# Masked cross-attention, then a routed mixture-of-experts feed-forward

A Trainium2 kernel in raw Bass, and a series of changes to it. Each change is traced through the code, then its result is given.

The kernel runs `attention` over `NG` = 8 groups of 512 tokens and then `feed_forward`, with the activations held in `x_res` in SBUF throughout. In attention the tensor engine builds queries, keys, values and masked scores whose per-head maximum the vector engine takes, recomputes the scores with that maximum subtracted, and multiplies the exponentials by value blocks `vb` whose extra column of ones yields the softmax denominator. Most operands are kept as a rounded high part and a remainder, such as `p_hi` and `p_lo`, to recover precision. The scalar engine makes most of the high parts and the exponentials, the vector engine the remainders, reductions and quotients, gpsimd most of the initial memsets, the inverse standard deviations and the output bias, and the sync engine issues the loads. Each engine runs its own program, and within each `nc.Block()` only explicit semaphore counts order one engine's work against another's.

## The inputs

The reference program's inputs, by name, type and shape:

~~~text
x: float32 [4, 1024, 256]
ctx_1024: float32 [4, 77, 256]
mask_Bx1xSxS2_bk1: bool [4, 1, 1024, 77]
L0_xattn_wq: float32 [256, 256]
L0_xattn_bq: float32 [256]
L0_xattn_wk: float32 [256, 256]
L0_xattn_bk: float32 [256]
L0_xattn_wv: float32 [256, 256]
L0_xattn_bv: float32 [256]
L0_xattn_wo: float32 [256, 256]
L0_xattn_bo: float32 [256]
L0_ffn_router: float32 [256, 8]
L0_ffn_experts_gate: float32 [8, 256, 128]
L0_ffn_experts_up: float32 [8, 256, 128]
L0_ffn_experts_down: float32 [8, 128, 256]
L0_ffn_shared_gate: float32 [256, 256]
L0_ffn_shared_up: float32 [256, 256]
L0_ffn_shared_down: float32 [256, 256]
~~~

## The kernel

This version passes the check below. Parts that the changes do not touch are left out, as marked.

~~~python
from contextlib import ExitStack
import numpy as np
import concourse.bass as bass
from concourse import mybir
F32 = mybir.dt.float32
F32R = mybir.dt.float32r
BF16 = mybir.dt.bfloat16
F16 = mybir.dt.float16
U8 = mybir.dt.uint8
ALU = mybir.AluOpType
ACT = mybir.ActivationFunctionType
AX = mybir.AxisListType
B, S, D = 4, 1024, 256
KEYS, HEADS, HD = 77, 16, 16
E, DE, DS = 8, 128, 256
P = 128
C = D // P
HC = HEADS // C
GT = 512
TG = GT // P
NG = B * S // GT
NT = B * S // P
HK = HC * KEYS
NJ = (HK + P - 1) // P
VW = HD + 1
MASKED = -(2.0 ** 120)
EPS = 1e-5
MROW = 96
HC_UNIT = 6
UNITS = [(0, 6), (6, 12), (12, 16)]
TILE_HEADS = [(P * j // KEYS, min(P * (j + 1) - 1, HK - 1) // KEYS - P * j // KEYS + 1) for j in range(NJ)]
NHMAX = max(n for _, n in TILE_HEADS)
def constants():
    f = np.arange(NJ * P)
    head, key = f // KEYS, f % KEYS
    live = f < HK
    sel = np.zeros((P, C, NJ * P), np.float32)
    for c in range(C):
        sel[key[live], c, f[live]] = 1.0
        sel[MROW + head[live] + c * HC, c, f[live]] = -1.0
        sel[MROW + HEADS + head[live] + c * HC, c, f[live]] = -1.0
    vmask = np.zeros((P, NJ, NHMAX), np.float32)
    for j, (h0, n) in enumerate(TILE_HEADS):
        for h in range(n):
            rows = f[(f // P == j) & live & (head == h0 + h)]
            vmask[rows % P, j, h] = 1.0
    ksel = np.zeros((P, HC), np.float32)
    ksel[np.arange(P), np.arange(P) // HD] = 1.0 / np.sqrt(HD)
    return {"c_sel": sel.reshape(P, -1), "c_vmask": vmask.reshape(P, -1), "c_ksel": ksel,
            "c_ident": np.eye(P, dtype=np.float32)}
def build(nc, a, out, kscr):
    with nc.sbuf_tensor("x_res", [P, NT, D], F32) as x_res, nc.sbuf_tensor("ident", [P, P], F32) as ident:
        attention(nc, a, kscr, x_res, ident)
        feed_forward(nc, a, out, x_res, ident)
def attention(nc, a, kscr, x_res, ident):
    ctx = ExitStack()
    with ctx:
        def sb(name, shape, dt=F32):
            return ctx.enter_context(nc.sbuf_tensor(name, shape, dt))
        def ps(name, shape, dt=F32):
            return ctx.enter_context(nc.psum_tensor(name, shape, dt))
        def sem(name):
            return ctx.enter_context(nc.semaphore(name))
        def f32(ap):
            return ap.bitcast(F32)
        ident_b = sb("ident_b", [P, P], BF16)
        sel_raw = sb("sel_raw", [P, C * NJ * P])
        sel_r = sb("sel_r", [P, C, NJ * P], F32R)
        sel_b = sb("sel_b", [KEYS, C, NJ * P], BF16)
        vmask = sb("vmask", [P, NJ, NHMAX])
        ksel = sb("ksel", [P, HC])
        w_raw = sb("w_raw", [P, 4, C, D])
        w_hi = sb("w_hi", [P, 2, C, D], F32R)
        w_lo = sb("w_lo", [P, 2, C, D], F32R)
        bq = sb("bq", [P, C])
        bk = sb("bk", [P, C])
        bv = sb("bv", [1, D])
        bo = sb("bo", [P, D])
        ones1 = sb("ones1", [1, P])
        ctx_t = sb("ctx_t", [P, C, B * KEYS])
        kt = sb("kt", [P, C, B, KEYS])
        v_part = sb("v_part", [KEYS, B, HEADS + 1, 3, VW], BF16)
        v_rest = sb("v_rest", [KEYS, B, D])
        vb = sb("vb", [P, B, C, NJ, NHMAX, 3, VW], BF16)
        kb = sb("kb", [P, C, HC, KEYS])
        kb_part = sb("kb_part", [P, 2, C, HK], F32R)
        kcur = sb("kcur", [P, 2, C, HK], F32R)
        kmax = sb("kmax", [P, C, HK], F32R)
        mk_raw = sb("mk_raw", [P, NG, TG * KEYS], U8)
        mt_raw = sb("mt_raw", [KEYS, NG, GT], U8)
        hold = sb("hold", [P, 1])
        mbias = sb("mbias", [P, 2, TG, KEYS], BF16)
        rhs_mm = sb("rhs_mm", [P, 2, GT], F32R)
        stats = sb("stats", [P, TG, 6])
        mv = sb("mv", [P, TG, 2])
        ve = sb("ve", [P, TG])
        rstd = sb("rstd", [P, TG])
        pow_e = sb("pow_e", [P, TG])
        xn = sb("xn", [P, TG, D])
        xnt_hi = sb("xnt_hi", [P, TG, C, P], F32R)
        xnt_lo = sb("xnt_lo", [P, TG, C, P], F32R)
        q_hi = sb("q_hi", [P, 2, C, GT], F32R)
        q_lo = sb("q_lo", [P, 2, C, GT], F32R)
        mx = sb("mx", [P, TG, HEADS])
        mm = sb("mm", [P, TG, 2 * HEADS], F32R)
        pf = sb("pf", [P, 2, GT])
        p_hi = sb("p_hi", [P, C * NJ, GT], F16)
        p_lo = sb("p_lo", [P, C * NJ, GT], BF16)
        allmasked = sb("allmasked", [P, TG, HEADS])
        nanfix = sb("nanfix", [P, 2, TG, HEADS])
        den = sb("den", [P, TG, HEADS])
        rden = sb("rden", [P, TG, HEADS])
        o = sb("o", [P, TG, D])
        ot_hi = sb("ot_hi", [P, TG, C, P], F32R)
        ot_lo = sb("ot_lo", [P, TG, C, P], F32R)
        ps_mx = [ps(f"ps_mx{i}", [P, 512]) for i in range(2)]
        ps_sc = [ps(f"ps_sc{i}", [P, GT]) for i in range(2)]
        ps_t = [ps(f"ps_t{i}", [P, 2, C, P]) for i in range(2)]
        ps_q = [ps(f"ps_q{i}", [P, 512]) for i in range(2)]
        const_in = sem("const_in")
        wattn_in = sem("wattn_in")
        x_in = sem("x_in")
        mask_in = sem("mask_in")
        consts_ready = sem("consts_ready")
        w_hi_ready = sem("w_hi_ready")
        w_lo_ready = sem("w_lo_ready")
        zeroed = sem("zeroed")
        rhs_zeroed = sem("rhs_zeroed")
        kt_mm = sem("kt_mm")
        kt_ready = sem("kt_ready")
        v_mm = sem("v_mm")
        v1_ready = sem("v1_ready")
        r1_ready = sem("r1_ready")
        v2_ready = sem("v2_ready")
        v3_ready = sem("v3_ready")
        kb_raw_done = sem("kb_raw_done")
        kb_hi_done = sem("kb_hi_done")
        kb_lo_done = sem("kb_lo_done")
        kb_stored = sem("kb_stored")
        vb_mm = sem("vb_mm")
        vb_done = sem("vb_done")
        kmax_in = sem("kmax_in")
        kcur_in = sem("kcur_in")
        mask_ready = sem("mask_ready")
        stats_ready = sem("stats_ready")
        rstd_ready = sem("rstd_ready")
        stat_step = sem("stat_step")
        aggr_step = sem("aggr_step")
        xn_ready = sem("xn_ready")
# ... lines 150 to 164 left out
        sc_filled = sem("sc_filled")
        p_hi_ready = sem("p_hi_ready")
        pf_ready = sem("pf_ready")
        p_lo_ready = sem("p_lo_ready")
        pv_filled = sem("pv_filled")
# ... lines 170 to 180 left out
        Q, K, V, O = range(4)
        NCONST = 16 * 4
        NATTN = 16 * (4 + 4 + 1)
# ... lines 184 to 186 left out
            def load_x(g):
                if g:
                    sp.wait_ge(x_in, 16 * g)
                sp.dma_start(x_res[:, g * TG:(g + 1) * TG, :], x_v[g]).then_inc(x_in, 16)
            load_x(0)
            sp.dma_start(mk_raw[:], mk_v.rearrange("g p k -> p g k")).then_inc(mask_in, 16)
            sp.dma_start(mt_raw[:], mt_v.rearrange("g k t -> k g t")).then_inc(mask_in, 16)
            sp.dma_start(ident[:], a["c_ident"]).then_inc(const_in, 16)
            for i, name in enumerate(("wq", "wk", "wv", "wo")):
                sp.dma_start(w_raw[:, i], a[name].rearrange("(c p) n -> p c n", p=P)).then_inc(wattn_in, 16)
            sp.dma_start(ctx_t[:], a["ctx_t"].rearrange("(c p) n -> p c n", p=P)).then_inc(wattn_in, 16)
            sp.dma_start(bq[:], a["bq"]).then_inc(wattn_in, 16)
            sp.dma_start(bk[:], a["bk"]).then_inc(wattn_in, 16)
            sp.dma_start(bv[:], a["bv"]).then_inc(wattn_in, 16)
            sp.dma_start(bo[:], a["bo"].to_broadcast([P, D])).then_inc(wattn_in, 16)
            sp.dma_start(sel_raw[:], a["c_sel"]).then_inc(const_in, 16)
            sp.dma_start(vmask[:].rearrange("p j h -> p (j h)"), a["c_vmask"]).then_inc(const_in, 16)
            sp.dma_start(ksel[:], a["c_ksel"]).then_inc(const_in, 16)
            for g in range(1, NG):
                load_x(g)
            for b in range(1, B):
                sp.wait_ge(kb_lo_done, b + 1)
                sp.dma_start(kscr[b], f32(kb_part[:]).rearrange("p h c n -> p (h c n)")).then_inc(kb_stored, 16)
                if b == 1:
                    sp.wait_ge(kb_stored, 16)
                    sp.wait_ge(mx_filled, 3 * TG * 2)
                    sp.dma_start(f32(kmax[:]).rearrange("p c n -> p (c n)"), kscr[1, :, 0:C * HK]).then_inc(kmax_in, 16)
            sp.wait_ge(kb_stored, 16 * (B - 1))
            for b in range(1, B):
                if b > 1:
                    sp.wait_ge(mx_filled, 3 * TG * 2 * b)
                    sp.dma_start(f32(kmax[:]).rearrange("p c n -> p (c n)"), kscr[b, :, 0:C * HK]).then_inc(kmax_in, 16)
                sp.wait_ge(sc_filled, C * NJ * 2 * b)
                sp.dma_start(f32(kcur[:]).rearrange("p h c n -> p (h c n)"), kscr[b]).then_inc(kcur_in, 16)
        @block.gpsimd
        def _(pool):
            g_ = nc.gpsimd
            g_.memset(ones1[:], 1.0).then_inc(zeroed, 1)
            g_.memset(pow_e[:], -0.5).then_inc(zeroed, 1)
            g_.memset(v_part[:], 0.0).then_inc(zeroed, 1)
            pool.wait_ge(zeroed, 3)
            g_.memset(v_part[:, :, 0:HEADS, 0, HD:], 1.0).then_inc(zeroed, 1)
            def norm(g):
                pool.wait_ge(stats_ready, g + 1)
                g_.tensor_tensor(rstd[:], ve[:], pow_e[:], ALU.pow).then_inc(rstd_ready, 1)
            def biased(g):
                pool.wait_ge(xn_ready, g + 1)
                for i in range(TG):
                    at = x_res[:, bass.ds(g * TG + i, 1), :].rearrange("p o d -> p (o d)")
                    g_.tensor_tensor(at, at, bo[:], ALU.add).then_inc(xb_ready, 1)
            norm(0)
            pool.wait_ge(wattn_in, NATTN)
            biased(0)
            norm(1)
            biased(1)
            norm(2)
            biased(2)
            with pool.Fori(3, NG) as g:
                norm(g)
                biased(g)
        @block.scalar
        def _(act):
            def copy(dst, src):
                return nc.scalar.activation(dst, src, ACT.Copy)
            act.wait_ge(wattn_in, NATTN)
            copy(w_hi[:, 0], w_raw[:, Q]).then_inc(w_hi_ready, 1)
            copy(w_hi[:, 1], w_raw[:, O]).then_inc(w_hi_ready, 1)
            def project(g, u):
                for k in range(2):
                    act.wait_ge(xt_filled, 2 * g + k + 1)
                    act.wait_ge(q_filled, C * g)
                    copy(xnt_hi[:, 2 * k:2 * k + 2], ps_t[k][:]).then_inc(xt_hi_ready, 1)
                for c in range(C):
                    act.wait_ge(q_filled, C * g + c + 1)
                    nc.scalar.activation(q_hi[:, u, c], ps_q[c][:], ACT.Identity, bias=bq[:, c:c + 1]).then_inc(q_hi_ready, 1)
            def keys_high(b):
                act.wait_ge(kb_raw_done, b + 1)
                if b >= 2:
                    act.wait_ge(kb_stored, 16 * (b - 1))
                dst = kb_part if b else kcur
                src = kb[:].rearrange("p c h k -> p c (h k)")
                copy(dst[:, 0], src).then_inc(kb_hi_done, 1)
                if b == 0:
                    copy(kmax[:], src).then_inc(kb_hi_done, 1)
            def exps(g, js):
                for j in js:
                    rows = min(P, HK - (j % NJ) * P)
                    act.wait_ge(sc_filled, C * NJ * g + j + 1)
                    if not (isinstance(g, int) and g == 0):
                        act.wait_ge(pv_filled, TG * g)
                    nc.scalar.activation(p_hi[0:rows, j], ps_sc[j % 2][0:rows], ACT.Exp).then_inc(p_hi_ready, 1)
                    if not (isinstance(g, int) and g == 0 and j < 2):
                        act.wait_ge(p_lo_ready, C * NJ * g + j - 1)
                    nc.scalar.activation(pf[0:rows, j % 2], ps_sc[j % 2][0:rows], ACT.Exp).then_inc(pf_ready, 1)
            def heads_transposed(g):
                for k in range(2):
                    act.wait_ge(ot_filled, 2 * g + k + 1)
                    copy(ot_hi[:, 2 * k:2 * k + 2], ps_t[k][:]).then_inc(ot_hi_ready, 1)
            act.wait_ge(const_in, NCONST)
            copy(ident_b[:], ident[:]).then_inc(consts_ready, 1)
            keys_high(0)
            project(0, 0)
            copy(sel_b[:].rearrange("p c n -> p (c n)"), sel_raw[0:KEYS]).then_inc(consts_ready, 1)
            copy(sel_r[:].rearrange("p c n -> p (c n)"), sel_raw[:]).then_inc(consts_ready, 1)
            act.wait_ge(zeroed, 4)
            for n in range(2):
                act.wait_ge(v_mm, n + 1)
                for k in range(2):
                    last = copy(v_part[:, 2 * n + k, 0:HEADS, 0, 0:HD],
                                ps_mx[n][0:KEYS, k * D:(k + 1) * D].rearrange("p (h d) -> p h d", d=HD))
                last.then_inc(v1_ready, 1)
            for n in range(2):
                act.wait_ge(r1_ready, n + 1)
                for k in range(2):
                    last = copy(v_part[:, 2 * n + k, 0:HEADS, 1, 0:HD],
                                v_rest[:, 2 * n + k].rearrange("p (h d) -> p h d", d=HD))
                last.then_inc(v2_ready, 1)
            project(1, 1)
            def step(g, u, scores_next, project_next):
                exps(g, range(C * NJ))
                if isinstance(g, int) and g < 2:
                    keys_high(g + 1)
                    if g == 1:
                        keys_high(3)
                if project_next:
                    project(g + 2, u)
                heads_transposed(g)
            for g in range(2):
                step(g, g, True, True)
            with act.Fori(2, NG - 3, 2) as r:
                for u in range(2):
                    step(r + u, u, True, True)
            step(NG - 2, 0, True, False)
            step(NG - 1, 1, False, False)
        @block.vector
        def _(dve):
            v_ = nc.vector
            def masks(g, u):
                if not (isinstance(g, int) and g < 2):
                    dve.wait_ge(sc_filled, C * NJ * (g - 1))
                v_.tensor_scalar(mbias[:, u].rearrange("p i k -> p (i k)"),
                                 mk_raw[:, bass.ds(g, 1)].rearrange("p o k -> p (o k)"),
                                 MASKED, None, ALU.mult).then_inc(mask_ready, 1)
                v_.tensor_scalar(rhs_mm[0:KEYS, u], mt_raw[:, bass.ds(g, 1)].rearrange("p o k -> p (o k)"),
                                 MASKED, None, ALU.mult).then_inc(mask_ready, 1)
            def nans(g, u):
                v_.tensor_scalar(allmasked[:], mx[:], MASKED / 2, 3e38, ALU.is_le, ALU.mult).then_inc(nan_step, 1)
                dve.wait_ge(nan_step, g + 1)
                v_.tensor_scalar(nanfix[:, u], allmasked[:], 3e38, 0.0, ALU.mult, ALU.mult).then_inc(nan_ready, 1)
            def stats_of(g):
                dve.wait_ge(x_in, (g + 1) * 16)
                for i in range(TG):
                    v_.bn_stats(stats[:, i], x_res[:, bass.ds(g * TG + i, 1), :].rearrange("p o d -> p (o d)")
                                ).then_inc(stat_step, 1)
                dve.wait_ge(stat_step, TG * (g + 1))
                v_.memset(hold[:], 0.0)
                for i in range(TG):
                    v_.bn_aggr(mv[:, i], stats[:, i]).then_inc(aggr_step, 1)
                dve.wait_ge(aggr_step, TG * (g + 1))
                v_.tensor_scalar(ve[:], mv[:, :, 1], EPS, None, ALU.add).then_inc(stats_ready, 1)
            def normalise(g):
                dve.wait_ge(rstd_ready, g + 1)
                if not (isinstance(g, int) and g == 0):
                    dve.wait_ge(xt_filled, 2 * g)
                for i in range(TG):
                    last = v_.tensor_scalar(xn[:, i], x_res[:, bass.ds(g * TG + i, 1), :].rearrange("p o d -> p (o d)"),
                                            mv[:, i, 0:1], rstd[:, i:i + 1], ALU.subtract, ALU.mult)
                last.then_inc(xn_ready, 1)
            def flat(ap):
                return ap.rearrange("p t c q -> p (t c q)")
            def project(g, u):
                for k in range(2):
                    dve.wait_ge(xt_hi_ready, 2 * g + k + 1)
                    v_.tensor_tensor(flat(xnt_lo[:, 2 * k:2 * k + 2]), flat(ps_t[k][:]),
                                     f32(flat(xnt_hi[:, 2 * k:2 * k + 2])), ALU.subtract).then_inc(xt_lo_ready, 1)
                for c in range(C):
                    dve.wait_ge(q_hi_ready, C * g + c + 1)
                    v_.scalar_tensor_tensor(q_lo[:, u, c], ps_q[c][:], bq[:, c:c + 1], f32(q_hi[:, u, c]), ALU.add,
                                            ALU.subtract).then_inc(q_lo_ready, 1)
            def exp_low(g, j):
                rows = min(P, HK - (j % NJ) * P)
                dve.wait_ge(pf_ready, C * NJ * g + j + 1)
                v_.tensor_tensor(p_lo[0:rows, j], pf[0:rows, j % 2], p_hi[0:rows, j], ALU.subtract).then_inc(p_lo_ready, 1)
            def maxima(g, units):
                for n in units:
                    i, k = n // 3, n % 3
                    h0, h1 = UNITS[k]
                    dve.wait_ge(mx_filled, 3 * TG * g + n + 1)
                    v_.tensor_reduce(mx[:, i, h0:h1],
                                     ps_mx[n % 2][:, 0:(h1 - h0) * KEYS].rearrange("p (h k) -> p h k", k=KEYS),
                                     AX.X, ALU.max).then_inc(mx_used, 1)
            def maxima_parts(g, u):
                dve.wait_ge(mx_used, 3 * TG * (g + 1))
                v_.tensor_copy(mm[:, :, 0:HEADS], mx[:]).then_inc(mx_hi_step, 1)
                dve.wait_ge(mx_hi_step, g + 1)
                v_.tensor_tensor(mm[:, :, HEADS:], mx[:], f32(mm[:, :, 0:HEADS]), ALU.subtract
                                 ).then_inc(mm_ready, 1)
                nans(g, u)
                dve.wait_ge(mt_filled, g + 1)
                v_.tensor_copy(rhs_mm[MROW:, u], flat(ps_t[1][0:2 * HEADS])).then_inc(mt_ready, 1)
            def heads(g, u):
                dve.wait_ge(nan_ready, g + 1)
                for t in range(TG):
                    num = ps_q[t % 2][:, 0:HEADS * VW].rearrange("p (h v) -> p h v", v=VW)
                    dve.wait_ge(pv_filled, TG * g + t + 1)
                    v_.tensor_tensor(den[:, t], num[:, :, HD], nanfix[:, u, t], ALU.add).then_inc(den_step, 1)
                    dve.wait_ge(den_step, TG * g + t + 1)
                    v_.reciprocal(rden[:, t], den[:, t]).then_inc(rden_step, 1)
                    dve.wait_ge(rden_step, TG * g + t + 1)
                    v_.tensor_tensor(o[:, t].rearrange("p (h d) -> p h d", d=HD), num[:, :, 0:HD],
                                     rden[:, t].unsqueeze(2).to_broadcast([P, HEADS, HD]), ALU.mult).then_inc(o_ready, 1)
            def residual(g, t):
                dve.wait_ge(op_filled, TG * g + t + 1)
                dve.wait_ge(xb_ready, TG * (g + 1))
                at = x_res[:, bass.ds(g * TG + t, 1), :].rearrange("p o d -> p (o d)")
                v_.tensor_tensor(at, ps_q[t % 2][:, 0:D], at, ALU.add).then_inc(x1_ready, 1)
            def heads_transposed(g, k):
                dve.wait_ge(ot_hi_ready, 2 * g + k + 1)
                v_.tensor_tensor(flat(ot_lo[:, 2 * k:2 * k + 2]), flat(ps_t[k][:]),
                                 f32(flat(ot_hi[:, 2 * k:2 * k + 2])), ALU.subtract).then_inc(ot_lo_ready, 1)
            def keys_of(b):
                for c in range(C):
                    last = v_.tensor_tensor(kb[:, c], kt[:, c, b].unsqueeze(1).to_broadcast([P, HC, KEYS]),
                                            ksel[:].unsqueeze(2).to_broadcast([P, HC, KEYS]), ALU.mult)
                last.then_inc(kb_raw_done, 1)
                dve.wait_ge(kb_hi_done, b + 2 if b else 1)
                dst = kb_part if b else kcur
                v_.tensor_tensor(dst[:, 1], kb[:].rearrange("p c h k -> p c (h k)"), f32(dst[:, 0]), ALU.subtract
                                 ).then_inc(kb_lo_done, 1)
                dve.wait_ge(kb_hi_done, b + 2)
                dve.wait_ge(kb_lo_done, b + 1)
            def values_of(b):
                for c in range(C):
                    for k, (j0, j1) in enumerate(((0, 3), (3, NJ))):
                        dve.wait_ge(vb_mm, 4 * b + 2 * c + k + 1)
                        n = j1 - j0
                        v_.tensor_tensor(vb[:, b, c, j0:j1].rearrange("p j h k v -> p j h (k v)"),
                                         ps_q[k][:, 0:n * NHMAX * 3 * VW].rearrange("p (j h w) -> p j h w", j=n, h=NHMAX),
                                         vmask[:, j0:j1].unsqueeze(3).to_broadcast([P, n, NHMAX, 3 * VW]), ALU.mult
                                         ).then_inc(vb_done, 1)
# ... lines 427 to 429 left out
            for c in range(C):
                dve.wait_ge(kt_mm, c + 1)
                v_.tensor_scalar(kt[:, c].rearrange("p b k -> p (b k)"), ps_sc[c][:, 0:B * KEYS], bk[:, c:c + 1], None,
                                 ALU.add).then_inc(kt_ready, 1)
            for n, i in ((0, Q), (1, O)):
# ... lines 435 to 499 left out
        @block.tensor
        def _(pe):
            mm_ = nc.tensor.matmul
            def transposed(bank, rows):
                for k in range(2):
                    for c in range(C):
                        last = nc.tensor.transpose(bank[:, k, c], rows[:, k, c * P:(c + 1) * P], ident[:])
                return last
            def split_product(dst, pairs):
                todo = [(l, r) for lh, ll, rh, rl in pairs for l, r in ((lh, rh), (ll, rh), (lh, rl))]
                for n, (l, r) in enumerate(todo):
                    last = mm_(dst, l, r, start=(n == 0), stop=(n == len(todo) - 1))
                return last
            def project(g, u):
                pe.wait_ge(xn_ready, g + 1)
                for k in range(2):
                    if k == 1 and not (isinstance(g, int) and g == 0):
                        pe.wait_ge(mt_ready, g)
                    transposed(ps_t[k], xn[:, 2 * k:2 * k + 2]).then_inc(xt_filled, 1)
                pe.wait_ge(xt_lo_ready, 2 * g + 2)
                for c in range(C):
                    split_product(ps_q[c][:], [(w_hi[:, 0, k, c * P:(c + 1) * P], w_lo[:, 0, k, c * P:(c + 1) * P],
                                                xnt_hi[:, :, k, :], xnt_lo[:, :, k, :]) for k in range(C)]
                                  ).then_inc(q_filled, 1)
            def values_of(b):
                for c in range(C):
                    for k, (j0, j1) in enumerate(((0, 3), (3, NJ))):
                        if 4 * b + 2 * c + k >= 2:
                            pe.wait_ge(vb_done, 4 * b + 2 * c + k - 1)
                        for j in range(j0, j1):
                            at = c * HC + TILE_HEADS[j][0]
                            w = NHMAX * 3 * VW
                            last = mm_(ps_q[k][:, (j - j0) * w:(j - j0 + 1) * w], sel_b[:, c, j * P:(j + 1) * P],
                                       v_part[:, b, at:at + NHMAX].rearrange("p h k v -> p (h k v)"), start=True, stop=True)
                        last.then_inc(vb_mm, 1)
            pe.wait_ge(wattn_in, NATTN)
            for c in range(C):
                for k in range(C):
                    last = mm_(ps_sc[c][:, 0:B * KEYS], w_raw[:, K, k, c * P:(c + 1) * P], ctx_t[:, k],
                               start=(k == 0), stop=(k == C - 1))
                last.then_inc(kt_mm, 1)
            pe.wait_ge(zeroed, 4)
            for b in range(B):
                dst = ps_mx[b // 2][0:KEYS, (b % 2) * D:(b % 2 + 1) * D]
                for k in range(C):
                    mm_(dst, ctx_t[:, k, b * KEYS:(b + 1) * KEYS], w_raw[:, V, k], start=(k == 0), stop=False)
                last = mm_(dst, ones1[0:1, 0:KEYS], bv[0:1, :], start=False, stop=True)
                if b % 2:
                    last.then_inc(v_mm, 1)
            pe.wait_ge(const_in, NCONST)
            pe.wait_ge(w_lo_ready, 2)
            def maxima(g, u, n):
                i, k = n // 3, n % 3
                h0, h1 = UNITS[k]
                bank = ps_mx[n % 2]
                mm_(bank[:, 0:(h1 - h0) * KEYS], ident_b[:],
                    mbias[:, u, i].unsqueeze(1).to_broadcast([P, h1 - h0, KEYS]), start=True, stop=True)
                for c in range(C):
                    lo, hi = max(h0, c * HC), min(h1, (c + 1) * HC)
                    if lo < hi:
                        last = mm_(bank[:, (lo - h0) * KEYS:(hi - h0) * KEYS], q_hi[:, u, c, i * P:(i + 1) * P],
                                   kmax[:, c, (lo - c * HC) * KEYS:(hi - c * HC) * KEYS],
                                   start=False, stop=True, skip_group_check=True)
                last.then_inc(mx_filled, 1)
            def maxima_begin(g):
                pe.wait_ge(q_hi_ready, C * (g + 1))
                pe.wait_ge(mask_ready, 2 * (g + 1))
                if isinstance(g, int) and g < 2:
                    pe.wait_ge(kb_hi_done, 2)
                else:
                    pe.wait_ge(kmax_in, (g // 2) * 16)
            def maxima_transposed(g):
                pe.wait_ge(mm_ready, g + 1)
                for i in range(TG):
                    last = nc.tensor.transpose(ps_t[1][0:2 * HEADS, i // 2, i % 2], f32(mm[:, i]), ident[:])
                last.then_inc(mt_filled, 1)
            def scores(g, u, n):
                c, j = divmod(n, NJ)
                rows = min(P, HK - j * P)
                dst = ps_sc[n % 2][0:rows]
                at = slice(j * P, j * P + rows)
                mm_(dst, sel_r[:, c, at], rhs_mm[:, u], start=True, stop=False)
                mm_(dst, kcur[:, 0, c, at], q_hi[:, u, c], start=False, stop=False)
                mm_(dst, kcur[:, 1, c, at], q_hi[:, u, c], start=False, stop=False)
                mm_(dst, kcur[:, 0, c, at], q_lo[:, u, c], start=False, stop=True).then_inc(sc_filled, 1)
            def values(g, t):
                if t >= 2:
                    pe.wait_ge(o_ready, TG * g + t - 1)
                for n in range(C * NJ):
                    c, j = divmod(n, NJ)
                    rows = min(P, HK - j * P)
                    h0, nh = TILE_HEADS[j]
                    dst = ps_q[t % 2][:, (c * HC + h0) * VW:(c * HC + h0 + nh) * VW]
                    for i, (p, part) in enumerate(((p_hi, 0), (p_hi, 1), (p_hi, 2), (p_lo, 0), (p_lo, 1))):
                        last = mm_(dst, p[0:rows, n, t * P:(t + 1) * P],
                                   vb[0:rows, bass.ds(g // 2, 1), c, j, 0:nh, part, :].rearrange("p o h v -> p (o h) v"),
                                   start=(n == 0 and i == 0), stop=True, skip_group_check=True)
                last.then_inc(pv_filled, 1)
            def heads_transposed(g, k):
                pe.wait_ge(o_ready, TG * g + 2 * k + 2)
                transposed(ps_t[k], o[:, 2 * k:2 * k + 2]).then_inc(ot_filled, 1)
            def out_projection(g, t):
                pe.wait_ge(ot_lo_ready, 2 * g + t // 2 + 1)
                if t >= 2:
                    pe.wait_ge(x1_ready, TG * g + t - 1)
                split_product(ps_q[t % 2][:, 0:D], [(ot_hi[:, t, k], ot_lo[:, t, k], w_hi[:, 1, k], w_lo[:, 1, k])
                                                    for k in range(C)]).then_inc(op_filled, 1)
            project(0, 0)
            pe.wait_ge(consts_ready, 3)
            pe.wait_ge(rhs_zeroed, 1)
            pe.wait_ge(v3_ready, 2)
            pe.wait_ge(q_lo_ready, C)
            values_of(0)
            maxima_begin(0)
            for n in range(3 * TG):
                if n >= 2:
                    pe.wait_ge(mx_used, n - 1)
                maxima(0, 0, n)
            maxima_transposed(0)
            pe.wait_ge(vb_done, 4)
            project(1, 1)
            def step(g, u, scores_next, project_next):
                pe.wait_ge(mt_ready, g + 1)
                pe.wait_ge(q_lo_ready, C * (g + 1))
                if not (isinstance(g, int) and g < 2):
                    pe.wait_ge(kcur_in, (g // 2) * 16)
                else:
                    pe.wait_ge(kb_lo_done, 1)
                if scores_next:
                    maxima_begin(g + 1)
                unit = 0
                for n in range(C * NJ):
                    if not (isinstance(g, int) and g == 0 and n < 2):
                        pe.wait_ge(pf_ready, C * NJ * g + n - 1)
                    scores(g, u, n)
                    while scores_next and unit * C * NJ < 3 * TG * (n + 1):
                        pe.wait_ge(mx_used, 3 * TG * (g + 1) + unit - 1)
                        maxima(g + 1, 1 - u, unit)
                        unit += 1
                if scores_next:
                    maxima_transposed(g + 1)
                if isinstance(g, int) and g < 2:
                    values_of(g + 1)
                    if g == 1:
                        values_of(3)
                    pe.wait_ge(vb_done, 4 * (g + 2 if g == 0 else 4))
                pe.wait_ge(p_lo_ready, C * NJ * (g + 1))
                if not (isinstance(g, int) and g == 0):
                    pe.wait_ge(x1_ready, TG * g)
                for t in range(TG):
                    values(g, t)
# ... lines 651 to 667 left out
def feed_forward(nc, a, out, x_res, ident):
    ctx = ExitStack()
    with ctx:
        def sb(name, shape, dt=F32):
            return ctx.enter_context(nc.sbuf_tensor(name, shape, dt))
        def ps(name, shape, dt=F32):
            return ctx.enter_context(nc.psum_tensor(name, shape, dt))
        def sem(name):
            return ctx.enter_context(nc.semaphore(name))
        def f32(ap):
            return ap.bitcast(F32)
        NU = (E + 2) // 2
# ... lines 680 to 695 left out
        xn = sb("xn2", [P, TG, D])
        rt = sb("rt", [P, GT])
        cur_hi = sb("cur_hi", [P, 2, C, P], F32R)
        cur_lo = sb("cur_lo", [P, 2, C, P], F32R)
# ... lines 700 to 774 left out
        def _(pool):
            g_ = nc.gpsimd
            g_.memset(pow_e[:], -0.5).then_inc(pow_ready, 1)
            g_.iota(iota[:], [[0, NT], [1, E]], base=-E, channel_multiplier=0,
                    allow_small_or_imprecise_dtypes=True).then_inc(iota_ready, 1)
            g_.memset(rt[:], 0.0).then_inc(pow_ready, 1)
            pool.wait_ge(pow_ready, 2)
            def rows(g):
                pool.wait_ge(stats_ready, g + 1)
                g_.tensor_tensor(rstd[:], ve[:], pow_e[:], ALU.pow).then_inc(rstd_ready, 1)
            rows(0)
            with pool.Fori(1, NG) as g:
                rows(g)
            def current(t, u):
                for dst, src in ((cur_hi, x2_hi), (cur_lo, x2_lo)):
                    g_.tensor_copy(dst[:, u], f32(src[:, bass.ds(t, 1)]).rearrange("p o c q -> p (o c) q")
                                   ).then_inc(cur_ready, 1)
            pool.wait_ge(x2_lo_ready, 2 * NG)
# ... lines 793 to 798 left out
        @block.scalar
        def _(act):
            def copy(dst, src):
                return nc.scalar.activation(dst, src, ACT.Copy)
            act.wait_ge(r_in, 16)
            copy(r_hi[:], r_raw[:]).then_inc(r_parts, 1)
            def rows(g):
                for i in range(0, TG, 2):
                    act.wait_ge(xt_filled, 2 * g + i // 2 + 1)
                    copy(x2_hi[:, bass.ds(g * TG + i, 2)], ps_a[:]).then_inc(x2_hi_ready, 1)
                act.wait_ge(rt_filled, g + 1)
                copy(rt[0:E], ps_b[0:E, :]).then_inc(rt_ready, 1)
            rows(0)
            with act.Fori(1, NG) as g:
                rows(g)
            act.wait_ge(shifted, 1)
            nc.scalar.activation(prob[:], work[:], ACT.Exp).then_inc(exped, 1)
            for n, e in enumerate(order):
                act.wait_ge(w_in[n % 2], 48 * (n // 2 + 1))
                copy(gu_hi[:, :, e], raw[:, n % 2, 0:C]).then_inc(w_hi_ready, 1)
                copy(dn_hi[:, e], raw[:, n % 2, C]).then_inc(w_hi_ready, 1)
            def silu(n, b):
                act.wait_ge(gu_filled, n + 1)
                nc.scalar.activation(sg[:, b], ps_gu[b][:, :, 0:DE], ACT.Silu).then_inc(silu_ready, 1)
            def hidden(n, b):
                act.wait_ge(ht_filled, n + 1)
                copy(ht_hi[:, b], ps_ht[b][:]).then_inc(ht_hi_ready, 1)
            def step(t, u, first):
                for m in range(NU):
                    n, b = NU * t + m, (NU * u + m) % 2
                    silu(n, b)
                    if not (first and m == 0):
                        hidden(n - 1, 1 - b)
            step(0, 0, True)
            step(1, 1, False)
            step(2, 0, False)
            with act.Fori(3, NT - 1, 2) as r:
                step(r, 1, False)
                step(r + 1, 0, False)
# ... lines 838 to 840 left out
        def _(dve):
            v_ = nc.vector
            dve.wait_ge(r_parts, 1)
            v_.tensor_tensor(r_lo[:], r_raw[:], f32(r_hi[:]), ALU.subtract).then_inc(r_parts, 1)
            def rows(g):
                def row(i):
                    return x_res[:, bass.ds(g * TG + i, 1), :].rearrange("p o d -> p (o d)")
# ... lines 848 to 867 left out
                v_.tensor_copy(logit[:, bass.ds(g * TG, TG)], ps_b[:].rearrange("p (t e) -> p t e", e=P)[:, :, 0:E]
                               ).then_inc(lg_ready, 1)
            rows(0)
            with dve.Fori(1, NG) as g:
                rows(g)
            steps = [0]
            def link(ins):
                steps[0] += 1
                ins.then_inc(route_step, 1)
                dve.wait_ge(route_step, steps[0])
            def spread(ap):
                return ap.unsqueeze(2).to_broadcast([P, NT, E])
            def choose(values, one):
                link(v_.tensor_reduce(top[:], values[:], AX.X, ALU.max))
                link(v_.tensor_tensor(one[:], values[:], spread(top[:]), ALU.is_equal))
                link(v_.scalar_tensor_tensor(one[:], one[:], -float(E), iota[:], ALU.mult, ALU.add))
                link(v_.tensor_reduce(at1[:], one[:], AX.X, ALU.min))
                link(v_.tensor_scalar(at1[:], at1[:], -float(E) - 1.0, float(E), ALU.min, ALU.add))
                link(v_.tensor_tensor(one[:], iota[:], spread(at1[:]), ALU.is_equal))
# ... lines 887 to 914 left out
            def hidden(n, b):
                dve.wait_ge(ht_hi_ready, n + 1)
                v_.tensor_tensor(ht_lo[:, b], ps_ht[b][:], f32(ht_hi[:, b]), ALU.subtract).then_inc(ht_lo_ready, 1)
            def finish(t, u):
                dve.wait_ge(dn_filled, NU * (t + 1))
                at = x_res[:, bass.ds(t, 1), :].rearrange("p o d -> p (o d)")
                v_.tensor_tensor(at, ps_y[u][:], at, ALU.add).then_inc(y_used, 1)
            def step(t, u, first):
                for m in range(NU):
                    n, b = NU * t + m, (NU * u + m) % 2
                    gated(n, b, t, m)
                    if not (first and m == 0):
                        hidden(n - 1, 1 - b)
                    if m == 2 and not first:
                        finish(t - 1, 1 - u)
# ... lines 930 to 939 left out
        def _(pe):
            mm_ = nc.tensor.matmul
            pe.wait_ge(r_parts, 2)
            def rows(g):
                pe.wait_ge(xn_ready, g + 1)
                for i in range(0, TG, 2):
# ... lines 946 to 961 left out
                last.then_inc(lg_filled, 1)
            rows(0)
            with pe.Fori(1, NG) as g:
                rows(g)
            pe.wait_ge(w_lo_ready, 2 * (E + 2))
            def gate_up(t, u, n, b, m):
                if not isinstance(n, int) or n >= 2:
                    pe.wait_ge(h_ready, 2 * (n - 1))
                dst = ps_gu[b][:].rearrange("p e d -> p (e d)")
                i = 0
                for k in range(C):
                    for x, w in ((cur_hi, gu_hi), (cur_lo, gu_hi), (cur_hi, gu_lo)):
                        last = mm_(dst, x[:, u, k],
                                   w[:, k, 2 * m:2 * m + 2].rearrange("p e d -> p (e d)"), start=(i == 0), stop=(i == 5))
                        i += 1
                last.then_inc(gu_filled, 1)
            def hidden(n, b):
                pe.wait_ge(h_ready, 2 * (n + 1))
                if not isinstance(n, int) or n >= 2:
                    pe.wait_ge(ht_lo_ready, n - 1)
                for k in range(2):
                    last = nc.tensor.transpose(ps_ht[b][:, k], hid[:, b, k], ident[:])
                last.then_inc(ht_filled, 1)
# ... lines 985 to 1019 left out
_NAMES = {"x": "x", "wq": "L0_xattn_wq", "wk": "L0_xattn_wk", "wv": "L0_xattn_wv", "wo": "L0_xattn_wo",
# ... lines 1021 to 1023 left out
def kernel(**inputs):
# ... lines 1025 to 1034 left out
    arrays["mask_tok"] = m.reshape(NG, P, TG * KEYS)
    arrays["mask_key"] = np.ascontiguousarray(m.transpose(0, 3, 2, 1).reshape(NG, KEYS, GT))
    arrays.update(constants())
    nc = _bacc.Bacc("TRN2", target_bir_lowering=False, num_devices=1)
    aps = {n: nc.dram_tensor(n + "_d", v.shape, mybir.dt.from_np(v.dtype), kind="ExternalInput").ap()
           for n, v in arrays.items()}
    out = nc.dram_tensor("out_d", (B, S, D), F32, kind="ExternalOutput").ap()
    kscr = nc.dram_tensor("k_blocks", (B, P, 2 * C * HK), F32, kind="Internal").ap()
# ... lines 1043 to 1046 left out
~~~

## The check

Each version is built for the chip and then run in the instruction-level simulator with its race detector on. The run must end, and the outputs must be finite and agree with the reference within bounds. A version can fail by a data race (a PSUM bank conflict among them), a semaphore race, a deadlock, NaN or inf, wrong values, a read of memory that it has not written, or a refusal by the build. The simulator fills memory that was never written with NaN and refuses most reads of bytes that still belong to an earlier tile.

## Change 1, to the kernel above

~~~diff
--- before.py
+++ after.py
@@ -25,6 +25,7 @@
 VW = HD + 1
 MASKED = -(2.0 ** 120)
 EPS = 1e-5
+LIFT = 9.0
 MROW = 96
 HC_UNIT = 6
 UNITS = [(0, 6), (6, 12), (12, 16)]
@@ -96,6 +97,7 @@
         ve = sb("ve", [P, TG])
         rstd = sb("rstd", [P, TG])
         pow_e = sb("pow_e", [P, TG])
+        lift = sb("lift", [P, 1])
         xn = sb("xn", [P, TG, D])
         xnt_hi = sb("xnt_hi", [P, TG, C, P], F32R)
         xnt_lo = sb("xnt_lo", [P, TG, C, P], F32R)
@@ -105,7 +107,7 @@
         mm = sb("mm", [P, TG, 2 * HEADS], F32R)
         pf = sb("pf", [P, 2, GT])
         p_hi = sb("p_hi", [P, C * NJ, GT], F16)
-        p_lo = sb("p_lo", [P, C * NJ, GT], BF16)
+        p_lo = sb("p_lo", [P, C * NJ, GT], F16)
         allmasked = sb("allmasked", [P, TG, HEADS])
         nanfix = sb("nanfix", [P, 2, TG, HEADS])
         den = sb("den", [P, TG, HEADS])
@@ -226,6 +228,7 @@
             g_.memset(v_part[:], 0.0).then_inc(zeroed, 1)
             pool.wait_ge(zeroed, 3)
             g_.memset(v_part[:, :, 0:HEADS, 0, HD:], 1.0).then_inc(zeroed, 1)
+            g_.memset(lift[:], LIFT).then_inc(zeroed, 1)
             def norm(g):
                 pool.wait_ge(stats_ready, g + 1)
                 g_.tensor_tensor(rstd[:], ve[:], pow_e[:], ALU.pow).then_inc(rstd_ready, 1)
@@ -274,10 +277,12 @@
                     act.wait_ge(sc_filled, C * NJ * g + j + 1)
                     if not (isinstance(g, int) and g == 0):
                         act.wait_ge(pv_filled, TG * g)
-                    nc.scalar.activation(p_hi[0:rows, j], ps_sc[j % 2][0:rows], ACT.Exp).then_inc(p_hi_ready, 1)
+                    nc.scalar.activation(p_hi[0:rows, j], ps_sc[j % 2][0:rows], ACT.Exp,
+                                         bias=lift[0:rows]).then_inc(p_hi_ready, 1)
                     if not (isinstance(g, int) and g == 0 and j < 2):
                         act.wait_ge(p_lo_ready, C * NJ * g + j - 1)
-                    nc.scalar.activation(pf[0:rows, j % 2], ps_sc[j % 2][0:rows], ACT.Exp).then_inc(pf_ready, 1)
+                    nc.scalar.activation(pf[0:rows, j % 2], ps_sc[j % 2][0:rows], ACT.Exp,
+                                         bias=lift[0:rows]).then_inc(pf_ready, 1)
             def heads_transposed(g):
                 for k in range(2):
                     act.wait_ge(ot_filled, 2 * g + k + 1)
@@ -538,7 +543,7 @@
                     last = mm_(ps_sc[c][:, 0:B * KEYS], w_raw[:, K, k, c * P:(c + 1) * P], ctx_t[:, k],
                                start=(k == 0), stop=(k == C - 1))
                 last.then_inc(kt_mm, 1)
-            pe.wait_ge(zeroed, 4)
+            pe.wait_ge(zeroed, 5)
             for b in range(B):
                 dst = ps_mx[b // 2][0:KEYS, (b % 2) * D:(b % 2 + 1) * D]
                 for k in range(C):
~~~

It adds a constant 9.0, read from a new buffer `lift`, as the bias of both `Exp` activations in `exps`, stores `p_lo` in F16, and raises the tensor engine's `zeroed` threshold to 5. Two things are to be checked: whether the memset of `lift` is ordered before every activation in `exps` that reads it, and whether the lifted exponentials and their remainders fit F16 in `p_hi` and `p_lo`.

In the gpsimd block the memsets of `ones1`, `pow_e` and `v_part` bring `zeroed` to 3. After `pool.wait_ge(zeroed, 3)` come the memset of the ones column and `g_.memset(lift[:], LIFT).then_inc(zeroed, 1)`, so the block holds exactly five increments and none of them needs another engine. `pe.wait_ge(zeroed, 5)` stands ahead of every call of `scores`, and only `scores` increments `sc_filled`. Each activation in `exps` follows `act.wait_ge(sc_filled, C * NJ * g + j + 1)`. The memset of `lift` is therefore ordered before all reads, although the scalar engine's own wait still asks for 4.

`scores` subtracts both parts of the maximum, so in a row with an unmasked key the argument exceeds 9 only by rounding remainders. e^9 is about 8103, F16 ends at 65504, and that limit lies 2.09 higher in the exponent. Between 4096 and 8192 the F16 step is 4, so the remainder is at most 2, well inside F16. Numerator and the `HD` column `den` both carry e^9, which cancels in the quotient.

Verdict: it passes the check.

Result: the version passed the check.

## Change 2, to the kernel above

~~~diff
--- before.py
+++ after.py
@@ -96,6 +96,7 @@
         ve = sb("ve", [P, TG])
         rstd = sb("rstd", [P, TG])
         pow_e = sb("pow_e", [P, TG])
+        lift = sb("lift", [P, 1])
         xn = sb("xn", [P, TG, D])
         xnt_hi = sb("xnt_hi", [P, TG, C, P], F32R)
         xnt_lo = sb("xnt_lo", [P, TG, C, P], F32R)
@@ -538,7 +539,7 @@
                     last = mm_(ps_sc[c][:, 0:B * KEYS], w_raw[:, K, k, c * P:(c + 1) * P], ctx_t[:, k],
                                start=(k == 0), stop=(k == C - 1))
                 last.then_inc(kt_mm, 1)
-            pe.wait_ge(zeroed, 4)
+            pe.wait_ge(zeroed, 5)
             for b in range(B):
                 dst = ps_mx[b // 2][0:KEYS, (b % 2) * D:(b % 2 + 1) * D]
                 for k in range(C):
~~~

It allocates a new one-column SBUF buffer `lift` and raises the tensor engine's wait on `zeroed`, ahead of the value projections, from 4 to 5. Two things are to be checked: whether no instruction reads `lift` without a prior write, and whether the memsets on gpsimd increment `zeroed` as many times as the tensor engine's wait now asks for.

`lift = sb("lift", [P, 1])` only reserves a column of SBUF. No instruction names `lift` as an operand: both activations in `exps` run without a bias, and gpsimd has no memset of it. Nothing reads unwritten bytes there.

The increments of `zeroed` stand in the gpsimd block: `ones1`, `pow_e`, the zeros of `v_part`, and, after `pool.wait_ge(zeroed, 3)`, the ones column of `v_part`. That makes four. From `norm(0)` to the end of `attention`, gpsimd increments only `rstd_ready` and `xb_ready`. The scalar and tensor engines only wait on `zeroed`.

The tensor engine issues the key projections with their two increments of `kt_mm` and then parks at `pe.wait_ge(zeroed, 5)` with the count at 4. Behind that wait lie the value projections, `project(0, 0)` and every `scores`. `xt_filled` stays 0, so the scalar engine cannot get through its own `project(0, 0)`, which needs `xt_filled` at 1. `xt_hi_ready` and `q_hi_ready` then stay 0 for the vector engine. No instruction still pending on any engine adds to `zeroed`, so the fifth count never comes and the program cannot end.

Verdict: it deadlocks.

Result: the version deadlocked.

~~~text
DeadlockException: Deadlock detected!
simulate(): machine quiescent with 62 timeline(s) still parked — deadlock:
  core 0 I-118: parked on SemWait { wait: SyncWait { sync_type: semaphore, id: 125, ant_name: Some("stats_ready"), wait_mode: sem_ge_imm, wait_value: Some(2), wait_reg: None }, receive_overhead_ns: 35 }
  core 0 I-120: parked on DeviceAcquire { device: Engine { engine: Pool, component: WAIT_STAGE }, role: OTHER, parts: DeviceParts { mask: 65535, mode: 0 } }
  core 0 I-121: parked on DeviceAcquire { device: Engine { engine: Pool, component: WAIT_STAGE }, role: OTHER, parts: DeviceParts { mask: 65535, mode: 0 } }
  core 0 I-122: parked on DeviceAcquire { device: Engine { engine: Pool, component: WAIT_STAGE }, role: OTHER, parts: DeviceParts { mask: 65535, mode: 0 } }
[cut]
~~~

## Change 3, on top of change 1

This one passes the check and is taken as given; later changes start from it.

~~~diff
--- before.py
+++ after.py
@@ -293,7 +293,7 @@
             project(0, 0)
             copy(sel_b[:].rearrange("p c n -> p (c n)"), sel_raw[0:KEYS]).then_inc(consts_ready, 1)
             copy(sel_r[:].rearrange("p c n -> p (c n)"), sel_raw[:]).then_inc(consts_ready, 1)
-            act.wait_ge(zeroed, 4)
+            act.wait_ge(zeroed, 5)
             for n in range(2):
                 act.wait_ge(v_mm, n + 1)
                 for k in range(2):
~~~

## Change 4, on top of change 3

~~~diff
--- before.py
+++ after.py
@@ -107,7 +107,7 @@
         mm = sb("mm", [P, TG, 2 * HEADS], F32R)
         pf = sb("pf", [P, 2, GT])
         p_hi = sb("p_hi", [P, C * NJ, GT], F16)
-        p_lo = sb("p_lo", [P, C * NJ, GT], F16)
+        p_lo = sb("p_lo", [P, C * NJ, GT], BF16)
         allmasked = sb("allmasked", [P, TG, HEADS])
         nanfix = sb("nanfix", [P, 2, TG, HEADS])
         den = sb("den", [P, TG, HEADS])
~~~

It changes the dtype of `p_lo` from F16 to BF16, keeping the `lift` bias in `exps` and `p_hi` in F16. Two things are to be checked: whether BF16 holds the remainder from `exp_low` precisely enough for the products in `values` to meet the output bounds, and whether the lifted exponentials in `p_hi` stay within the finite range of F16.

`exp_low` writes `pf - p_hi` into `p_lo`. `p_hi` has 11 significant bits, so the remainder is at most 2^-11 of any weight in F16's normal range. BF16 keeps 8 significant bits, a relative error of at most 2^-8, which leaves at most 2^-19 of each such weight. Below that range the remainder itself is at most 2^-25, against a denominator of about 8103 or more. BF16 has the exponent range of fp32, so the factor e^9 costs no bits: the kernel above holds the unlifted remainder in BF16 at this same relative precision and meets the bounds. In `values` the numerator columns and the `HD` column of ones use the same `p_hi` and `p_lo`, so e^9 multiplies both and cancels in `heads`. The matmuls of `p_lo` against the BF16 `vb` keep the dtypes they have in the kernel above.

For `p_hi`, `scores` subtracts the maximum through the rows at `MROW`, in a high and a low part. What remains above zero, in a row with an unmasked key, is rounding, chiefly the remainders carried by `kcur[:, 1]` and `q_lo`. The argument with the bias stays close to 9 and the exponential close to 8103, while F16 is finite up to 65504, an argument of 11.09. Masked keys give 0.

Verdict: it passes the check.

Result: the version passed the check.
